# A change to a kernel

A Trainium2 kernel in raw Bass for eight cores. Each change is traced through the code before it is run; then its result is given, and at the end why.

## The inputs

From the reference program:

~~~python
kernel_name = 'mk_adj_preln_d4_adj_r2_ec4d1a'
~~~

The reference program's inputs, by name, type and shape, before any split over the cores:

~~~text
x: float32 [8, 1024, 128]
adj: int32 [8, 1024, 1024]
nodemask: float32 [8, 1024]
L0_gnn_weight: float32 [3, 128, 128]
L0_gnn_w_ih: float32 [384, 128]
L0_gnn_w_hh: float32 [384, 128]
L0_gnn_b_ih: float32 [384]
L0_gnn_b_hh: float32 [384]
L1_gnn_Wq: float32 [128, 128]
L1_gnn_Wk: float32 [128, 128]
L1_gnn_Wv: float32 [128, 128]
L1_gnn_Wo: float32 [128, 128]
L1_gnn_bo: float32 [128]
L2_gnn_W: float32 [128, 128]
L2_gnn_a: float32 [256, 1]
L3_gnn_W: float32 [128, 128]
L3_gnn_a: float32 [256, 1]
~~~

## The kernel

This version passes the check below. Parts that the changes do not touch are left out, as marked.

~~~python
from contextlib import ExitStack
from itertools import zip_longest
import concourse.bass as bass
from concourse import mybir
F32, BF16, F16, I32 = mybir.dt.float32, mybir.dt.bfloat16, mybir.dt.float16, mybir.dt.int32
ACT = mybir.ActivationFunctionType
ALU = mybir.AluOpType
P = 128
G, N, D = 8, 1024, 128
T = N // P
HALF = N // 2
TH = T // 2
LAYERS = 3
HEADS, HD = 8, 16
PAIRS = HEADS // 2
SLOT = 32
PARTS = 3
Q_BLOCKS = (0, 0, 1)
K_BLOCKS = (1, 0, 0)
ROWS = HD * len(Q_BLOCKS)
TOPS = 2
GROUP = P // 2
REST = HD * 2 * (PAIRS - 1)
# ... lines 24 to 26 left out
LAG = T // 2
UNIT_STEPS = T * PAIRS + LAG
AHEAD = 3
SLOPE = 0.2
EPS = 1e-5
NO_EDGE = -float(2 ** 100)
# ... lines 33 to 45 left out
PROBS = 16
OW = 132
GRU_COLS = {"ident": P, "wih_t": 3 * D, "w0_t": LAYERS * D, "whh_t": 3 * D, "bih": 3, "bhh": 3}
LATE_COLS = {"gat_wt": 2 * D, "gat_a": 4, "gat_arep": 4 * P, "wq": P + REST, "wk": P + REST, "wv": D, "wo": D,
             "wo_last": 2 * D, "bo": D, "slot_sum": P, "row_parts": 3}
def columns_of(tile, widths):
    at = 0
    for width in widths.values():
        yield tile[:, at:at + width]
        at += width
def build(nc, x, adj, adj_t, nodemask, gru_pack, late_pack, gat_w, out):
    with ExitStack() as ctx:
        def sb(name, shape, dt=F32):
            return ctx.enter_context(nc.sbuf_tensor(name, shape, dt))
        def sem(name):
            return ctx.enter_context(nc.semaphore(name))
        gru_s = sb("gru_s", [P, sum(GRU_COLS.values())])
        late_s = sb("late_s", [P, sum(LATE_COLS.values())])
        ident_s, wih_s, w0t_s, whh_s, bih_s, bhh_s = columns_of(gru_s, GRU_COLS)
        w0t_s = w0t_s.rearrange("p (l d) -> p l d", l=LAYERS)
        gwt_s, ga_s, garep_s, wq_s, wk_s, wv_s, wo_s, wo_last_s, bo_s, slotsum_s, rowparts_s = columns_of(late_s, LATE_COLS)
# ... lines 67 to 74 left out
        identb_s = sb("identb_s", [P, P], BF16)
        minus_s = sb("minus_s", [PARTS, P], BF16)
        alone_col = sb("alone_col", [P, T], BF16)
        alone_row = sb("alone_row", [1, N], BF16)
        top_parts = sb("top_parts", [P, T, PARTS], BF16)
        top_row = sb("top_row", [PARTS, N], BF16)
        mask_s = sb("mask_s", [P, T])
# ... lines 82 to 87 stand in the diff
        top_units = sb("top_units", [TOPS, N], F16)
        rowsq = sb("rowsq", [P, 2])
        bound = sb("bound", [P, 2])
        grow = sb("grow", [P, 2])
        product = sb("product", [P, 1])
        shrink = sb("shrink", [P, 1])
        hsum = sb("hsum", [P, 2])
        vsum = sb("vsum", [1, HEADS, HD])
        vrest = sb("vrest", [1, HEADS, HD])
        vparts = sb("vparts", [1, PARTS, HEADS, SLOT], BF16)
        vsum_rows = sb("vsum_rows", [PARTS, HEADS, SLOT], BF16)
# ... lines 99 to 104 stand in the diff
        hT = sb("hT", [P, N])
        stats = sb("stats", [P, T, 6])
        mv = sb("mv", [P, T, 2])
        rstd = sb("rstd", [P, T])
        var = sb("var", [P, T])
        minus_half = sb("minus_half", [P, T])
        h_parts = sb("h_parts", [P, 2, N], F16)
        work = sb("work", [P, PROBS, HALF])
        q_rows = sb("q_rows", [P, PAIRS, N], F16)
        k_rows = sb("k_rows", [P, PAIRS, N], F16)
        qp = sb("qp", [P, 2, N], F16)
        kp = sb("kp", [P, 2, N], F16)
        vp = sb("vp", [P, T, HEADS, SLOT])
        rowmax = sb("rowmax", [P, PAIRS, 2 * T])
        maxrest = sb("maxrest", [P, 2, 2 * TH])
        maxpart = sb("maxpart", [P, 2, 2 * TOPS * TH], F16)
        maxrow = sb("maxrow", [2 * TOPS * TH, 2, P], F16)
        pvs = stage[:, 2:4, :].rearrange("p a (b n) -> p (a b) n", b=2).bitcast(F32)
        rl = stage[:, 4, 0:HALF].bitcast(F32)
        first_hi = stage[:, 5, :].bitcast(F16).rearrange("p (i n) -> p i n", i=4)
# ... lines 125 to 131 left out
        psum = ctx.enter_context(nc.psum_tensor("banks", [P, 8, HALF], F32))
        halves = (slice(0, HALF), slice(HALF, N))
        quarters = (slice(0, HALF // 2), slice(HALF // 2, HALF))
        def two_banks(k):
            return psum[:, k:k + 2, :].rearrange("p a b -> p (a b)")
        workn = work[:, :, :].rearrange("p (a b) n -> p a (b n)", b=2)
        h_hi, h_lo = (h_parts[:, p, :] for p in range(2))
        wfold_s = q_rows[:, 0:LAYERS, 0:2 * 3 * D].bitcast(F32)
        result = ctxn[:, 0:2, :].rearrange("p a n -> p (a n)")
        aggT, rT, zT, tT, nT, wT, zhT = (workn[:, k, :] for k in range(1, 8))
        hs = workn[:, 5, :]
        ctx_all = xn[:, :, :].rearrange("p t d -> p (t d)")
        squares = q_rows[:, PAIRS - 1, 0:4 * (P + REST)].bitcast(F32).rearrange("p (k c) -> p k c", k=2)
        f1row = qp[:, :, :].rearrange("p a n -> p (a n)").bitcast(F32)
        qmask_s, kmask_s, kunit_s = (rowparts_s[:, i:i + 1] for i in range(3))
        w_rows = {0: wq_s, 1: wk_s}
        gy, gp = work[:, 0:YBUFS, :], work[:, YBUFS:YBUFS + GBUFS, :]
        gup, gexp = work[:, 12:14, :], work[:, 14:16, :]
# ... lines 150 to 152 left out
        f1_bank, f2_bank = (4, 7), (5, 6)
        last_sums, spread = 7, (4, 5, 6, 7)
        def score_bank(u):
            return (4, 7)[u % 2] if u < T else (4, 7, 5, 6)[u % 4]
        def sums(k, half):
            b = (bank_b, bank_a)[half][k][0]
            return psum[:, b:b + 2, 0:2 * OW].rearrange("p b (t c) -> p b t c", c=OW)
# ... lines 160 to 166 stand in the diff
                 "hs_ready hnat_ready hi_ready lo_ready agg_ready aggT_ready hn_ready r_ready "
# ... lines 168 to 174 stand in the diff
                 "gpv_step gout_ready elu_out result_ready mask_in divided ctx_in rcp_ready spread_ready last_divided wo_ready gfold_ready").split()
        S = {n: sem(n) for n in names}
        stage_in = [sem(f"stage_in{k}") for k in range(STAGES)]
        stage_used = [sem(f"stage_used{k}") for k in range(STAGES)]
        max_in = [sem(f"max_in{u}") for u in range(UNITS)]
        def row_uses(unit):
            hp, half = divmod(unit, 2)
            return [("row", unit, hp, half * TH + i, a) for i in range(TH) for a in range(2)]
        lead_uses = row_uses(0) + [("max", 0)] + row_uses(1)[:AHEAD]
        step_uses = row_uses(1)[AHEAD:]
        for unit in range(2, UNITS):
            rows = row_uses(unit)
            step_uses += rows[:1] + [("max", unit - 1)] + rows[1:]
        step_uses += [("max", UNITS - 1)] + [("sum", hp) for hp in range(PAIRS - 1)]
        slot_order = lead_uses + step_uses + [("sum", PAIRS - 1), ("wo",)]
        slot_at = {u: n for n, u in enumerate(slot_order)}
        def slot_bank(n):
            return 2 * (n % 2)
        def streams(step):
            at = [(half, *divmod(step - half * LAG, T)) for half in range(2)]
            return [(half, hp, kt) for half, hp, kt in at if step >= half * LAG and hp < PAIRS]
        jobs = [(step, half, hp, kt, a) for step in range(UNIT_STEPS) for a in (0, 1) for half, hp, kt in streams(step)]
# ... lines 197 to 203 stand in the diff
        ROW_LOADS = 2 * (len(Q_BLOCKS) + len(K_BLOCKS))
        def rows_of(eng, keys, part):
            blocks, src, dst = ((Q_BLOCKS, qp, q_rows), (K_BLOCKS, kp, k_rows))[keys]
            eng.wait_ge(S[("part1_ready", "part2_ready")[part]], 2 * (keys + 1))
            for n, p in enumerate(blocks):
                if p == part:
                    for a in range(2):
                        eng.dma_start(dst[a * GROUP + n * HD:a * GROUP + (n + 1) * HD, 1:PAIRS, :],
                                      src[a * REST // 2:(a + 1) * REST // 2, part, :]).then_inc(S["rows_in"], 16)
        @block.sync
        def _(sp):
            sp.dma_start(xs[:, :, :], x).then_inc(x_in, 16)
            for dst, src in gru_loads:
                sp.dma_start(dst, src).then_inc(gru_in, 16)
            for n in range(2 * T):
                k, t = n % STAGES, n % T
                if n == T:
                    for dst, src in late_loads:
                        sp.dma_start(dst, src).then_inc(late_in, 16)
                if n >= STAGES:
# ... lines 224 to 229 stand in the diff
                    sp.dma_start(k_rows[a * GROUP + ROWS:a * GROUP + ROWS + TOPS, hp, :], top_units[:, :]).then_inc(S["units_in"], 16)
            def contexts(hp):
                sp.wait_ge(S["divided"], hp + 1)
                for j in range(4):
                    row = (2 * hp + j % 2) * HD
                    sp.dma_start(ctx_all[row:row + HD, halves[j // 2]], ctxn[SLOT * j:SLOT * j + HD, hp, :]).then_inc(S["ctx_in"], 16)
            def maxima_in(unit):
                hp, half = divmod(unit, 2)
                sp.wait_ge(S["maxrow_ready"], unit + 1)
                for a in range(2):
                    row = a * GROUP + ROWS
                    sp.dma_start(q_rows[row:row + TOPS, hp, halves[half]],
                                 maxrow[a * TOPS * TH:(a + 1) * TOPS * TH, unit % 2, :]).then_inc(max_in[unit], 16)
            for p in range(2):
                for keys in range(2):
                    rows_of(sp, keys, p)
            maxima_in(0)
            sp.wait_ge(S["vsum_cut"], PARTS + 1)
            sp.dma_start(vsum_rows[:, :, :], vparts[:, :, :, :]).then_inc(S["vsum_in"], 16)
            for unit in range(1, UNITS):
                maxima_in(unit)
            for hp in range(PAIRS - 1):
                contexts(hp)
            for h in range(2):
                sp.wait_ge(S["result_ready"], h + 1)
                sp.dma_start(out[:, h * TH:(h + 1) * TH, :],
                             result[:, halves[h]].rearrange("p (t d) -> p t d", t=TH)).then_inc(stored, 16)
            sp.wait_ge(stored, 2 * 16)
        @block.gpsimd
        def _(pool):
# ... lines 260 to 266 left out
            pool.memset(qp[:, 0, 0:HALF], 1.0).then_inc(filled_s, 1)
            pool.memset(minus_half[:], -0.5).then_inc(filled_s, 1)
            pool.memset(vp[:, :, :, :], 0.0).then_inc(filled_s, 1)
            pool.wait_ge(filled_s, 3)
            pool.memset(vp[:, :, :, HD:HD + 1], 1.0).then_inc(filled_s, 1)
            pool.memset(wh[:, :, D:OW], 1.0).then_inc(filled_s, 1)
# ... lines 273 to 276 left out
            pool.memset(ones_b[:], 1.0).then_inc(filled_s, 1)
            pool.memset(all_but_one[:], 1.0 - N).then_inc(filled_s, 1)
# ... lines 279 to 282 left out
            pool.memset(vparts[:, 0, :, HD:HD + 1], float(N)).then_inc(filled_s, 1)
            pool.memset(hsum[:], 0.0).then_inc(filled_s, 1)
            pool.wait_ge(filled_s, FILLS)
            for n in range(T, 2 * T):
                k, t = n % STAGES, n % T
                pool.wait_ge(stage_in[k], 16 * (n // STAGES + 1))
                pool.tensor_scalar(noedge_t[:, t, :], stage[:, k, :], 0.0, NO_EDGE, ALU.is_le, ALU.mult
                                   ).then_inc(noedge_t_ready, 1)
# ... lines 291 to 295 left out
            pool.tensor_scalar(product[:], grow[:, 0:1], grow[:, 1:2], HD ** 0.5, ALU.mult, ALU.mult).then_inc(S["product_ready"], 1)
            deviations(0, 1)
            pool.wait_ge(S["vsum_saved"], 1)
            first, second, third = (vparts[:, p, :, 0:HD] for p in range(PARTS))
            pool.tensor_copy(first, vsum[:]).then_inc(S["vsum_cut"], 1)
            pool.wait_ge(S["vsum_cut"], 1)
            pool.tensor_tensor(vrest[:], vsum[:], first, ALU.subtract).then_inc(S["vsum_cut"], 1)
            pool.wait_ge(S["vsum_cut"], 2)
            pool.tensor_copy(second, vrest[:]).then_inc(S["vsum_cut"], 1)
            pool.wait_ge(S["vsum_cut"], 3)
            pool.tensor_tensor(third, vrest[:], second, ALU.subtract).then_inc(S["vsum_cut"], 1)
# ... lines 307 to 313 left out
        def _(dve):
# ... lines 315 to 330 left out
            def normalise_steps(h, summed=False):
# ... lines 332 to 350 left out
                for t in ts:
                    v.tensor_scalar(xn[:, t, :], xs[:, t, :], mv[:, t, 0:1], rstd[:, t:t + 1],
                                    ALU.subtract, ALU.mult).then_inc(S["norm_ready"], 1)
# ... lines 354 to 360 left out
            for h in range(2):
                dve.wait_ge(S["norm_ready"], TH * (h + 1))
                v.tensor_scalar(hs[:, halves[h]], flat(xn, h), 0.0, H_SCALE, ALU.max, ALU.mult).then_inc(S["hs_ready"], 1)
            dve.wait_ge(gru_in, 16 * len(gru_loads))
            v.tensor_tensor(brz_s[:], bih_s[:], bhh_s[:], ALU.add).then_inc(consts_ready, 1)
            dve.wait_ge(consts_ready, 1)
            v.tensor_scalar(nbz_s[:], brz_s[:, 1:2], -1.0, None, ALU.mult).then_inc(consts_ready, 1)
            for t in range(T):
                dve.wait_ge(stage_in[t], 16)
                v.tensor_scalar(edge01[:, t, :], stage[:, t, :], 0.0, None, ALU.not_equal).then_inc(edge_ready, 1)
                if t == 0:
                    for h in range(2):
                        dve.wait_ge(S["hi_ready"], h + 1)
                        v.tensor_tensor(h_lo[:, halves[h]], hs[:, halves[h]], h_hi[:, halves[h]], ALU.subtract
                                        ).then_inc(S["lo_ready"], 1)
            def no_edges(*ts):
                for t in ts:
                    v.tensor_scalar(noedge[:, t, :], stage[:, t, :], 0.0, NO_EDGE, ALU.is_le, ALU.mult
                                    ).then_inc(stage_used[t], 1)
            no_edges(*range(0, 4))
            v.tensor_copy(identb_s[:], ident_s[:]).then_inc(consts_ready, 1)
            v.tensor_copy(identh_s[:], ident_s[:]).then_inc(consts_ready, 1)
            v.tensor_scalar(minus_ident[:], ident_s[:], -1.0, None, ALU.mult).then_inc(consts_ready, 1)
            for l in range(LAYERS):
                for h in range(2):
                    c = halves[h]
                    if l:
# ... lines 388 to 400 stand in the diff
                    dve.wait_ge(S["hn_ready"], 2 * l + h + 1)
                    link(v.scalar_tensor_tensor(out=tT[:, c], in0=psum[:, h, :], scalar=bhh_s[:, 2:3], in1=rT[:, c],
                                                op0=ALU.add, op1=ALU.mult))
                    dve.wait_ge(S["n_ready"], 2 * l + h + 1)
                    v.tensor_tensor(tT[:, c], psum[:, 2 + h, :], tT[:, c], ALU.add).then_inc(S["t_ready"], 1)
                    dve.wait_ge(S["zT_ready"], 2 * l + h + 1)
                    link(v.tensor_tensor(zhT[:, c], zT[:, c], hT[:, c], ALU.mult))
                    dve.wait_ge(S["nT_ready"], 2 * l + h + 1)
                    dve.wait_ge(S["wT_ready"], 2 * l + h + 1)
                    link(v.tensor_tensor(tT[:, c], nT[:, c], wT[:, c], ALU.mult))
                    v.tensor_tensor(hT[:, c], tT[:, c], zhT[:, c], ALU.add).then_inc(S["h_ready"], 1)
            for h in range(2):
                dve.wait_ge(S["back_ready"], h + 1)
                link(v.tensor_tensor(flat(xs, h), psum[:, h, :], flat(xs, h), ALU.add))
            normalise(0, 1)
            for i, (keys, h, bank) in enumerate(FIRST_ROWS):
                dve.wait_ge(S["first_hi_ready"], i + 1)
                v.scalar_tensor_tensor(out=(q_rows, k_rows)[keys][:, 0, halves[h]], in0=first_hi[:, i, :], scalar=(qmask_s, kmask_s)[keys],
                                       in1=psum[:, bank, :], op0=ALU.mult, op1=ALU.add).then_inc(S["rows0_ready"], 1)
            for t in range(T):
                dve.wait_ge(stage_used[t], 1)
            def empty(use):
                n, kind = slot_at[use], use[0]
                bank = slot_bank(n)
                dve.wait_ge(S["slot_ready"], n + 1)
                if kind == "row":
                    _, unit, hp, t, a = use
                    if n >= 2:
                        dve.wait_ge(S["slot_free"], n - 1)
                    v.tensor_tensor_reduce(junk[:, n % 2, :], two_banks(bank), noedge[:, t, :], 1.0, LOWEST,
# ... lines 431 to 440 left out
                elif kind == "sum":
# ... lines 442 to 445 left out
                    v.tensor_tensor(ctxn[:, hp, :], pvs[:, hp, :], rl[:], ALU.mult).then_inc(S["slot_free"], 1)
                    dve.wait_ge(S["slot_free"], n + 1)
                    dve.sem_inc(S["divided"], 1)
            def last_contexts():
# ... lines 450 to 455 left out
                def divide(i):
                    c = slice(i * P, (i + 1) * P)
                    dve.wait_ge(S["spread_ready"], i + 1)
                    v.tensor_tensor(ctxn[:, hp, c], pvs[:, hp, c], psum[:, spread[i], 0:P], ALU.mult).then_inc(S["last_divided"], 1)
# ... lines 460 to 471 left out
            def cut_maxima(unit):
                hp, half = divmod(unit, 2)
                tops = rowmax[:, hp, :].rearrange("p (a t) -> p a t", a=2)[:, :, half * TH:(half + 1) * TH]
                rest = maxrest[:, unit % 2, :].rearrange("p (a t) -> p a t", a=2)
# ... lines 476 to 479 left out
                v.scalar_tensor_tensor(out=parts[:, :, 1, :], in0=parts[:, :, 0, :], scalar=-TOP_UNIT, in1=rest,
                                       op0=ALU.mult, op1=ALU.add).then_inc(S["maxpart_ready"], 1)
            dve.wait_ge(noedge_t_ready, T)
# ... lines 483 to 497 left out
            for k in range(2):
# ... lines 499 to 501 left out
                def maxima(half):
                    c = slice(half * TH, (half + 1) * TH)
                    part = [top_parts[:, c, p] for p in range(PARTS)]
                    dve.wait_ge(S["rowmax_done"], k * T + (half + 1) * TH)
                    dve.wait_ge(S["fcol_saved"], WH_BANKS * (k + 1))
                    v.tensor_scalar(gm[:, c], mf2[:, c], SLOPE, None, ALU.mult).then_inc(S["small"], 1)
# ... lines 508 to 514 left out
                    v.tensor_tensor(part[2], gx[:, c], part[1], ALU.subtract).then_inc(S["top_ready"], 1)
# ... lines 516 to 564 left out
                for u in range(STEPS):
# ... lines 566 to 572 left out
                    elif u == T + 4:
                        for _ in range(3 if k == 0 else 2):
                            next(first_half, None)
                    elif u in (T + 5, T + 6):
                        next(first_half, None)
                for _ in first_half:
                    pass
                next_norm = normalise_steps(0) if k == 0 else iter(())
                for _ in range(NORM_FIRST):
                    next(next_norm, None)
                for _ in zip_longest(next_norm, epilogue_steps(1)):
                    pass
                if k == 0:
                    normalise(1)
        @block.scalar
        def _(act):
            a = nc.scalar
# ... lines 590 to 597 stand in the diff
            turn_in(0)
            act.wait_ge(wfold_psum, 1)
            for l in range(LAYERS):
                a.copy(wfold_s[:, l, :], psum[:, 4 + l, 0:3 * D]).then_inc(wfold_ready, 1)
            act.wait_ge(consts_ready, 2)
            for l in range(LAYERS):
                if l:
                    for h in range(2):
                        act.wait_ge(S["hnat_ready"], 2 * (l - 1) + h + 1)
                        a.activation(h_hi[:, halves[h]], psum[:, h, :], ACT.Copy, scale=H_SCALE).then_inc(S["hi_ready"], 1)
                for h in range(2):
                    c = halves[h]
                    act.wait_ge(S["agg_ready"], 2 * l + h + 1)
                    a.activation(aggT[:, c], psum[:, 2 + h, :], ACT.Copy, scale=1.0 / H_SCALE).then_inc(S["aggT_ready"], 1)
                    act.wait_ge(S["r_ready"], 2 * l + h + 1)
                    a.activation(rT[:, c], psum[:, 4 + h, :], ACT.Sigmoid, bias=brz_s[:, 0:1]).then_inc(S["rT_ready"], 1)
                    act.wait_ge(S["z_ready"], 2 * l + h + 1)
                    a.activation(zT[:, c], psum[:, 6 + h, :], ACT.Sigmoid, bias=brz_s[:, 1:2]).then_inc(S["zT_ready"], 1)
                    a.activation(wT[:, c], psum[:, 6 + h, :], ACT.Sigmoid, bias=nbz_s[:], scale=-1.0).then_inc(S["wT_ready"], 1)
                    act.wait_ge(S["t_ready"], 2 * l + h + 1)
                    a.activation(nT[:, c], tT[:, c], ACT.Tanh, bias=bih_s[:, 2:3]).then_inc(S["nT_ready"], 1)
            act.wait_ge(S["sumsq_psum"], 1)
            a.activation(bound[:], psum[:, 4, 0:2], ACT.Copy, scale=float(P * 2 ** -20)).then_inc(S["sumsq_saved"], 1)
            act.wait_ge(folded, 1)
            for k in range(2):
                a.activation(warep_s[:, k, 0, :], psum[:, 6 + k, 0:P], ACT.Copy, scale=1.0 - SLOPE).then_inc(S["gfold_ready"], 1)
                a.copy(warep_s[:, k, 1, :], psum[:, 6 + k, P:2 * P]).then_inc(S["gfold_ready"], 1)
                a.activation(gw_s[:, k, D:D + 2], psum[:, 6 + k, 2 * P:2 * P + 2], ACT.Copy, scale=1.0 - SLOPE
                             ).then_inc(S["gfold_ready"], 1)
                a.activation(gw_s[:, k, D + 2:D + 3], psum[:, 6 + k, 2 * P + 1:2 * P + 2], ACT.Copy, scale=SLOPE
                             ).then_inc(S["gfold_ready"], 1)
            act.wait_ge(S["grow_ready"], 1)
            for keys in range(2):
                a.activation(w_rows[keys], w_rows[keys], ACT.Copy, scale=grow[:, keys:keys + 1]).then_inc(S["weights_grown"], 1)
# ... lines 632 to 644 stand in the diff
                if keys:
# ... lines 646 to 659 stand in the diff
                act.wait_ge(S["pv_done"], hp * T + half * LAG + T)
                a.copy(pvs[rows, hp, :], psum[rows, 7, :]).then_inc(S["pair_saved"], 1)
            act.wait_ge(S["shrink_ready"], 1)
            for n, (step, half, hp, kt, _) in enumerate(jobs):
                act.wait_ge(S["score_ready"], n + 1)
                if n >= PROBS:
                    act.wait_ge(S["pv_done"], jobs[n - PROBS][0] + 1)
                a.activation(work[:, n % PROBS, :], psum[:, 4 + n % 3, :], ACT.Exp, scale=shrink[:]).then_inc(S["prob_ready"], 1)
                if step >= 2 and n == first_job[step] + 1:
                    for unit in unit_ends(step - 2):
# ... lines 670 to 672 left out
            a.copy(alone_row[:], psum[0:1, 7, :].bitcast(BF16)).then_inc(S["alone_saved"], 1)
            for k in range(2):
                turn_in(2 + k, bank_a[k], (0, 1) if k == 0 else (1,))
                def projected(b):
                    tiles = slice(b * PER_BANK, min((b + 1) * PER_BANK, T))
                    n = tiles.stop - tiles.start
                    return tiles, psum[:, wh_banks[k][b], 0:n * WEXT].rearrange("p (t c) -> p t c", c=WEXT)
                def columns(b):
                    act.wait_ge(S["wh_psum"], WH_BANKS * k + b + 1)
                    tiles, o = projected(b)
                    a.copy(fcol[:, tiles, :], o[:, :, D:WEXT]).then_inc(S["fcol_saved"], 1)
                def states(b):
                    tiles, o = projected(b)
                    a.copy(wh[:, tiles, 0:D], o[:, :, 0:D]).then_inc(S["wh_ready"], 1)
                for h in range(2):
                    act.wait_ge(S["f1_psum"], 2 * k + h + 1)
                    a.copy(f1row[:, halves[h]], psum[:, f1_bank[h], :]).then_inc(S["f1_ready"], 1)
# ... lines 690 to 729 left out
        def _(pe):
            mm = nc.tensor.matmul
# ... lines 732 to 749 left out
            def natural(l, h):
                pe.wait_ge(S["h_ready"], 2 * (l - 1) + h + 1)
                for t in range(TH):
                    last = nc.tensor.transpose(psum[:, h, t * P:(t + 1) * P],
                                               hT[:, (h * TH + t) * P:(h * TH + t + 1) * P], ident_s[:])
                return last
# ... lines 756 to 758 left out
            def aggregate(l, sources, targets):
                for m, ready in ((h_hi, "hi_ready"), (h_lo, "lo_ready")):
                    for s in sources:
# ... lines 762 to 764 left out
                        for h in targets:
                            last = mm(psum[:, 2 + h, :], m[:, s * P:(s + 1) * P], edge01[:, s, halves[h]],
                                      start=(m is h_hi and s == 0), stop=(m is h_lo and s == T - 1))
                return last
            def input_gates(l, h):
                c = halves[h]
                pe.wait_ge(S["lo_ready"], 2 * l + h + 1)
                mm(psum[:, h, :], whh_s[:, 2 * D:3 * D], hT[:, c], start=True, stop=True).then_inc(S["hn_ready"], 1)
                pe.wait_ge(S["aggT_ready"], 2 * l + h + 1)
                mm(psum[:, 4 + h, :], wfold_s[:, l, 0:D], aggT[:, c], start=False, stop=True).then_inc(S["r_ready"], 1)
                mm(psum[:, 2 + h, :], wfold_s[:, l, 2 * D:3 * D], aggT[:, c], start=True, stop=True).then_inc(S["n_ready"], 1)
                mm(psum[:, 6 + h, :], wfold_s[:, l, D:2 * D], aggT[:, c], start=False, stop=True).then_inc(S["z_ready"], 1)
            for l in range(LAYERS):
                if l == 0:
                    pe.wait_ge(wfold_ready, LAYERS)
                    for h in range(2):
                        pe.wait_ge(S["hT_ready"], h + 1)
# ... lines 782 to 784 left out
                    rest = (T - 1,)
                else:
                    natural(l, 0).then_inc(S["hnat_ready"], 1)
                    state_gates(0)
                    aggregate(l, tiles_of(0), (0, 1))
                    natural(l, 1).then_inc(S["hnat_ready"], 1)
                    state_gates(1)
                    rest = tiles_of(1)
                for h in range(2):
                    aggregate(l, rest, (h,)).then_inc(S["agg_ready"], 1)
                    input_gates(l, h)
            pe.wait_ge(S["rT_ready"], 2 * (LAYERS - 1) + 1)
# ... lines 797 to 816 stand in the diff
                if before:
                    pe.wait_ge(S["slot_free"], before[-1] + 1)
            def row_half(use, h):
                _, unit, hp, t, a = use
                rows = slice(a * GROUP, a * GROUP + ROWS)
                return mm(psum[:, slot_bank(slot_at[use]) + h, :], q_rows[rows, hp, t * P:(t + 1) * P],
                          k_rows[rows, hp, halves[h]], start=True, stop=True)
            def fill(use):
                n, kind = slot_at[use], use[0]
                bank = slot_bank(n)
                slots_free(n)
                if kind == "row":
                    for h in range(2):
                        last = row_half(use, h)
                elif kind == "max":
                    pe.wait_ge(S["maxpart_ready"], use[1] + 1)
                    last = nc.tensor.transpose(psum[0:2 * TOPS * TH, bank, :].bitcast(F16)[:, 0:P],
                                               maxpart[:, use[1] % 2, :], identh_s[:])
                elif kind == "sum":
                    pe.wait_ge(S["pair_saved"], 2 * use[1] + 2)
                    last = mm(psum[:, bank, :], slotsum_s[:], pvs[:, use[1], :], start=True, stop=True)
                last.then_inc(S["slot_ready"], 1)
            def project():
                rows = (PAIRS - 1) * 2 * HD
                for use in slot_order[-2:]:
                    slots_free(slot_at[use])
                pe.wait_ge(S["ctx_in"], 16 * 4 * (PAIRS - 1))
                for t in range(T):
                    mm(psum[:, t % TH, t // TH * P:(t // TH + 1) * P], ctx_all[0:rows, t * P:(t + 1) * P], wo_s[0:rows, :],
                       start=(t < TH), stop=False, skip_group_check=True)
            def project_last():
                hp = PAIRS - 1
                pe.wait_ge(S["pair_saved"], UNITS)
                for i in range(TH):
                    last = mm(psum[:, last_sums, 4 * i:4 * (i + 1)], pvs[:, hp, i * P:(i + 1) * P], slotsum_s[:, 0:P:SLOT],
                              start=True, stop=True)
                last.then_inc(S["slot_ready"], 1)
                pe.wait_ge(S["rcp_ready"], 1)
                for i in range(TH):
                    mm(psum[:, spread[i], 0:P], rl[:, i * P:(i + 1) * P], ident_s[:],
                       start=True, stop=True).then_inc(S["spread_ready"], 1)
                for i in range(TH):
                    pe.wait_ge(S["last_divided"], i + 1)
                    for h in range(2):
# ... lines 861 to 883 stand in the diff
                ns = range(first_job[step], first_job[step + 1])
                for n in ns:
                    _, half, hp, kt, a = jobs[n]
                    if kt == 0:
# ... lines 888 to 938 stand in the diff
                for turn in range(2):
                    rows = []
                    while todo and not rows:
                        if todo[0][0] == "sum" and step < T * todo[0][1] + LAG + T + 2:
                            break
                        use = todo.pop(0)
                        if use[0] == "row":
                            rows.append(use)
                        else:
                            fill(use)
                            if use[0] == "sum":
# ... lines 950 to 975 stand in the diff
                last = nc.tensor.transpose(psum[0:1, 7, :].bitcast(BF16)[:, t * P:(t + 1) * P], alone_col[:, t:t + 1], identb_s[:])
            last.then_inc(S["alone_psum"], 1)
            keep_warm(WARM_NORM, 4)
            for k in range(2):
                a_banks = bank_a[k]
                def less_rows(bank, rows):
                    return mm(psum[:, bank, :], minus_s[0:rows.shape[0], :], rows, start=False, stop=True, skip_group_check=True)
                def columns_of(f, bank, h):
                    return mm(psum[:, bank, :], warep_s[:, k, f, :], hT[:, halves[h]], start=True, stop=(f == 1), skip_group_check=True)
                def f2_of(h):
                    pe.wait_ge(S["hT_ready"], 2 * (2 + k) + h + 1)
                    columns_of(1, f2_bank[h], h).then_inc(S["f2_ready"], 1)
                def f1_of(h):
                    pe.wait_ge(S["alone_saved"], 1)
                    columns_of(0, f1_bank[h], h)
                    less_rows(f1_bank[h], alone_row[:, halves[h]]).then_inc(S["f1_psum"], 1)
# ... lines 992 to 1013 left out
                def gat_scores(u):
# ... lines 1015 to 1027 left out
                    less_rows(b, top_row[:, halves[half]]).then_inc(S["gscore_ready"], 1)
# ... lines 1029 to 1057 left out
def kernel(x, adj, nodemask, L0_gnn_weight, L0_gnn_w_ih, L0_gnn_w_hh, L0_gnn_b_ih, L0_gnn_b_hh,
# ... lines 1059 to 1062 left out
    def by_row(w):
# ... lines 1064 to 1066 left out
        rest = pairs[:, 1:].transpose(0, 2, 3, 1)
# ... lines 1068 to 1115 left out
~~~

## The check

Each version is built for the chip and then run in the instruction-level simulator with its race detector on. The run must end, and the outputs must be finite and agree with the reference within bounds. A version can fail by a data race, a semaphore race, a deadlock, NaN or inf, wrong values, a read of memory that it has not written, or a refusal by the build. The simulator fills memory that was never written with NaN and refuses most reads of bytes that still belong to an earlier tile. The race detector takes semaphore waits and drains, with what follows from them, as order. Queue order serves between TensorE's matmuls and transposes, except in the row-tile case below; on another engine it does not order a compute instruction's write after an earlier compute instruction's read, whatever the distance. It also counts as data races, when nothing orders them, two engines on one PSUM bank and 32-partition quadrant, reads included; two matmuls from different row tiles of one tiling mode into one bank and quadrant; and two Pool instructions in which different Q7 cores both read or both write the same 16 partitions, the cores being counted from each operand's start partition. A wait on an engine's compute instruction covers its earlier compute instructions. Most reads of SBUF or PSUM bytes last written under another tensor's name are refused, padding included.

## Change 1, to the kernel above

~~~diff
--- before.py
+++ after.py
@@ -82,6 +82,7 @@
         ones_s = sb("ones_s", [P, P])
         identh_s = sb("identh_s", [P, P], F16)
         minus_ident = sb("minus_ident", [P, P], F16)
+        minus_lows = sb("minus_lows", [P, P], F16)
         ones_b = sb("ones_b", [P, PARTS], BF16)
         all_but_one = sb("all_but_one", [PARTS, 1])
         lone = sb("lone", [PARTS, N], BF16)
@@ -99,6 +100,7 @@
         edge01 = sb("edge01", [P, T, N], F16)
         noedge = sb("noedge", [P, T, N], BF16)
         noedge_t = sb("noedge_t", [P, T, N], BF16)
+        crossed = sb("crossed", [P, T, HALF], BF16)
         stage = sb("stage", [P, STAGES, N], I32)
         xs = sb("xs", [P, T, D])
         xn = sb("xn", [P, T, D])
@@ -160,7 +162,7 @@
         gru_in, late_in = sem("gru_in"), sem("late_in")
         consts_ready, filled_s, folded, wfold_psum, wfold_ready = (
             sem(n) for n in ("consts_ready", "filled", "folded", "wfold_psum", "wfold_ready"))
-        CONSTS, FILLS = 5, 14
+        CONSTS, FILLS = 6, 14
         edge_ready, noedge_t_ready = sem("edge_ready"), sem("noedge_t_ready")
         x_in, stored = sem("x_in"), sem("stored")
         names = ("chain var_ready rstd_ready norm_ready turned hT_ready "
@@ -168,7 +170,7 @@
                  "n_ready z_ready rT_ready zT_ready wT_ready t_ready nT_ready h_ready back_ready "
                  "rowsq_ready sumsq_psum sumsq_saved bounded grow_ready product_ready shrink_ready weights_grown units_in "
                  "first_ready first_hi_ready rows0_ready proj_ready part1_ready rest_ready part2_ready rows_in maxpart_ready maxrow_ready rowmax_done "
-                 "lone_psum lone_ready vsum_psum vsum_saved vsum_cut vsum_in "
+                 "later_low later_rows hsum_ready crossed_in lone_psum lone_ready vsum_psum vsum_saved vsum_cut vsum_in "
                  "slot_ready slot_free v_psum v_ready score_ready prob_ready pv_done pair_saved "
                  "wh_psum wh_ready f2_ready f1_psum f1_ready fcol_saved alone_ready alone_psum alone_saved "
                  "small less_one top_ready top_psum toprow_ready gscore_ready relu_ready arg_ready gprob_ready "
@@ -197,7 +199,9 @@
         first_job = [sum(1 for j in jobs if j[0] < step) for step in range(UNIT_STEPS + 1)]
         def unit_ends(step):
             return [2 * hp + half for half, hp, kt in streams(step) if kt == T - 1]
-        FIRST_ROWS = ((0, 0, 0), (1, 0, 2), (1, 1, 1), (0, 1, 3))
+        FIRST_ROWS = ((0, 0, 0), (1, 0, 2), (1, 1, 1))
+        LATER_ROWS = 4
+        rest_bank = ((5, 6), (7, 4))
         block = ctx.enter_context(nc.Block())
         gru_loads = [(gru_s[:], gru_pack)]
         late_loads = [(late_s[:], late_pack), (gw_s[:, :, 0:D], gat_w)]
@@ -224,6 +228,10 @@
                     sp.wait_ge(stage_used[k], 1)
                 sp.dma_start(stage[:, k, :], (adj, adj_t)[n // T][t * P:(t + 1) * P, :]).then_inc(stage_in[k], 16)
             sp.dma_start(mask_s[:, :], nodemask).then_inc(S["mask_in"], 16)
+            sp.wait_ge(noedge_t_ready, T)
+            for r in range(2):
+                sp.dma_start(crossed[(1 - r) * GROUP:(2 - r) * GROUP, :, :], noedge_t[r * GROUP:(r + 1) * GROUP, :, HALF:N]
+                             ).then_inc(S["crossed_in"], 16)
             sp.wait_ge(filled_s, FILLS)
             for a in range(2):
                 for hp in range(1, PAIRS):
@@ -388,13 +396,13 @@
                         dve.wait_ge(S["hi_ready"], 2 * l + h + 1)
                         v.scalar_tensor_tensor(out=h_lo[:, c], in0=psum[:, h, :], scalar=H_SCALE, in1=h_hi[:, c],
                                                op0=ALU.mult, op1=ALU.subtract).then_inc(S["lo_ready"], 1)
-                if l:
-                    no_edges(*range(2 + 2 * l, 4 + 2 * l))
                 if l == 1:
+                    no_edges(*range(4, T))
                     dve.wait_ge(late_in, 16 * len(late_loads))
                     for keys in range(2):
                         v.tensor_tensor_reduce(squares[:, keys, :], w_rows[keys], w_rows[keys], 1.0, 0.0, ALU.mult, ALU.add,
                                                rowsq[:, keys:keys + 1]).then_inc(S["rowsq_ready"], 1)
+                    v.tensor_scalar(minus_lows[:], ident_s[:], qmask_s, None, ALU.mult).then_inc(consts_ready, 1)
                 for h in range(2):
                     c = halves[h]
                     dve.wait_ge(S["rT_ready"], 2 * l + h + 1)
@@ -590,8 +598,7 @@
             def turn_in(k, banks=(0, 1), hs=(0, 1)):
                 for h in hs:
                     act.wait_ge(S["turned"], 2 * k + h + 1)
-                    a.activation(hT[:, h * HALF:(h + 1) * HALF], psum[:, banks[h], :], ACT.Relu,
-                                 accum_out=hsum[:, h:h + 1] if k == 1 else None).then_inc(S["hT_ready"], 1)
+                    a.activation(hT[:, h * HALF:(h + 1) * HALF], psum[:, banks[h], :], ACT.Relu).then_inc(S["hT_ready"], 1)
             for h in range(2):
                 act.wait_ge(S["hs_ready"], h + 1)
                 a.copy(h_hi[:, halves[h]], hs[:, halves[h]]).then_inc(S["hi_ready"], 1)
@@ -632,13 +639,13 @@
             act.wait_ge(filled_s, FILLS)
             for h in range(2):
                 act.wait_ge(S["lone_psum"], h + 1)
-                a.activation(lone[:, halves[h]], psum[0:PARTS, 4 + h, :], ACT.Relu, scale=1.0 / NO_EDGE, bias=all_but_one[:]
+                a.activation(lone[:, halves[h]], psum[0:PARTS, 5 - h, :], ACT.Relu, scale=1.0 / NO_EDGE, bias=all_but_one[:]
                              ).then_inc(S["lone_ready"], 1)
             turn_in(1)
             def part(keys, h, p):
                 out = (qp, kp)[keys][0:REST, p, halves[h]]
                 act.wait_ge(S[("proj_ready", "rest_ready")[p]], 2 * keys + h + 1)
-                a.copy(out, psum[0:REST, 4 + 2 * keys + h, :]).then_inc(S[("part1_ready", "part2_ready")[p]], 1)
+                a.copy(out, psum[0:REST, rest_bank[keys][h], :]).then_inc(S[("part1_ready", "part2_ready")[p]], 1)
             act.wait_ge(noedge_t_ready, T)
             for i, (keys, h, bank) in enumerate(FIRST_ROWS):
                 act.wait_ge(S["first_ready"], i + 1)
@@ -646,14 +653,23 @@
                     a.activation(first_hi[:, i, :], psum[:, bank, :], ACT.Identity, bias=kunit_s).then_inc(S["first_hi_ready"], 1)
                 else:
                     a.copy(first_hi[:, i, :], psum[:, bank, :]).then_inc(S["first_hi_ready"], 1)
-            for p in range(2):
-                for keys in range(2):
-                    for h in range(2):
-                        part(keys, h, p)
+            n = len(FIRST_ROWS)
+            act.wait_ge(S["first_ready"], n + 1)
+            a.copy(first_hi[:, n, :], psum[:, LATER_ROWS, :]).then_inc(S["first_hi_ready"], 1)
+            act.wait_ge(S["later_low"], 1)
+            a.copy(q_rows[:, 0, halves[1]], psum[:, LATER_ROWS, :]).then_inc(S["later_rows"], 1)
+            for keys in range(2):
+                for h in range(2):
+                    part(keys, h, 0)
+            for h in range(2):
+                a.activation(workn[:, h, 0:HALF], hT[:, halves[h]], ACT.Copy, accum_out=hsum[:, h:h + 1]).then_inc(S["hsum_ready"], 1)
+            for keys in range(2):
+                for h in range(2):
+                    part(keys, h, 1)
             act.wait_ge(S["v_psum"], 2)
-            a.copy(vp[:, :, :, 0:HD], two_banks(4).rearrange("p (t h d) -> p t h d", t=T, h=HEADS)).then_inc(S["v_ready"], 1)
+            a.copy(vp[:, :, :, 0:HD], two_banks(5).rearrange("p (t h d) -> p t h d", t=T, h=HEADS)).then_inc(S["v_ready"], 1)
             act.wait_ge(S["vsum_psum"], 1)
-            a.copy(vsum[:], psum[0:1, 6, 0:D].rearrange("p (h d) -> p h d", h=HEADS)).then_inc(S["vsum_saved"], 1)
+            a.copy(vsum[:], psum[0:1, 7, 0:D].rearrange("p (h d) -> p h d", h=HEADS)).then_inc(S["vsum_saved"], 1)
             def save(unit):
                 hp, half = divmod(unit, 2)
                 rows = slice(half * GROUP, (half + 1) * GROUP)
@@ -797,20 +813,22 @@
             pe.wait_ge(S["rowsq_ready"], 2)
             pe.wait_ge(filled_s, FILLS)
             mm(psum[:, 4, 0:2], ones_s[:], rowsq[:], start=True, stop=True).then_inc(S["sumsq_psum"], 1)
-            for h in range(2):
-                natural(LAYERS, h).then_inc(S["back_ready"], 1)
+            def lone_rows(h):
+                for t in range(T):
+                    pe.wait_ge(noedge_t_ready, t + 1)
+                    last = mm(psum[0:PARTS, 5 - h, :], ones_b[:], noedge_t[:, t, halves[h]], start=(t == 0), stop=(t == T - 1))
+                last.then_inc(S["lone_psum"], 1)
+            natural(LAYERS, 0).then_inc(S["back_ready"], 1)
+            pe.wait_ge(S["rT_ready"], 2 * LAYERS)
+            lone_rows(0)
+            natural(LAYERS, 1).then_inc(S["back_ready"], 1)
             pe.wait_ge(late_in, 16 * len(late_loads))
             for k in range(2):
                 mm(psum[:, 6 + k, 0:2 * P], gwt_s[:, k, :], garep_s[:, k, :, :].rearrange("p c n -> p (c n)"), start=True, stop=True)
                 last = mm(psum[:, 6 + k, 2 * P:2 * P + 2], gwt_s[:, k, :], ga_s[:, k, :], start=True, stop=True)
             last.then_inc(folded, 1)
             pe.wait_ge(S["sumsq_saved"], 1)
-            pe.wait_ge(S["rT_ready"], 2 * LAYERS)
-            pe.wait_ge(noedge_t_ready, T)
-            for h in range(2):
-                for t in range(T):
-                    last = mm(psum[0:PARTS, 4 + h, :], ones_b[:], noedge_t[:, t, halves[h]], start=(t == 0), stop=(t == T - 1))
-                last.then_inc(S["lone_psum"], 1)
+            lone_rows(1)
             turn_out(1)
             def slots_free(n):
                 before = [m for m in range(n) if slot_bank(m) == slot_bank(n)]
@@ -861,23 +879,27 @@
                         last = mm(psum[:, i, h * P:(h + 1) * P], ctxn[:, hp, i * P:(i + 1) * P], wo_last_s[:, h, :],
                                   start=False, stop=True, skip_group_check=True)
                     last.then_inc(S["wo_ready"], 1)
-            def values():
-                for h in range(2):
-                    for t in range(TH):
-                        last = mm(psum[:, 4 + h, t * P:(t + 1) * P], hT[:, (h * TH + t) * P:(h * TH + t + 1) * P],
-                                  wv_s[:], start=True, stop=True)
-                    last.then_inc(S["v_psum"], 1)
+            def values(h):
+                pe.wait_ge(S["part2_ready"], 2)
+                for t in range(TH):
+                    last = mm(psum[:, 5 + h, t * P:(t + 1) * P], hT[:, (h * TH + t) * P:(h * TH + t + 1) * P],
+                              wv_s[:], start=True, stop=True)
+                last.then_inc(S["v_psum"], 1)
             def mask(n):
                 _, half, hp, kt, a = jobs[n]
                 if n >= 3:
                     pe.wait_ge(S["prob_ready"], n - 2)
-                mm(psum[:, 4 + n % 3, :], identb_s[:], noedge_t[:, kt, halves[half]], start=True, stop=False)
+                for r in range(2):
+                    rows, cols = slice(r * GROUP, (r + 1) * GROUP), slice((r ^ half) * GROUP, ((r ^ half) + 1) * GROUP)
+                    edges = (noedge_t[rows, kt, halves[0]], crossed[rows, kt, :])[half]
+                    mm(psum[cols, 4 + n % 3, :], identb_s[rows, rows], edges, start=True, stop=False, skip_group_check=True)
             def score(n):
                 _, half, hp, kt, a = jobs[n]
                 rows = slice(a * GROUP, a * GROUP + ROWS + TOPS)
                 mm(psum[:, 4 + n % 3, :], k_rows[rows, hp, kt * P:(kt + 1) * P], q_rows[rows, hp, halves[half]],
-                   start=False, stop=True).then_inc(S["score_ready"], 1)
-            def context(step):
+                   start=False, stop=True, skip_group_check=True).then_inc(S["score_ready"], 1)
+            def context(step, part):
+                cols = quarters[part]
                 pe.wait_ge(S["prob_ready"], first_job[step + 1])
                 if step == 0:
                     pe.wait_ge(S["vsum_in"], 16)
@@ -888,51 +910,79 @@
                         if hp:
                             pe.wait_ge(S["pair_saved"], 2 * hp + half - 1)
                         j = 2 * half + a
-                        mm(psum[SLOT * j:SLOT * (j + 1), 7, :], vsum_rows[:, 2 * hp + a, :], lone[:, halves[half]], start=True, stop=False)
+                        mm(psum[SLOT * j:SLOT * (j + 1), 7, cols], vsum_rows[:, 2 * hp + a, :], lone[:, halves[half]][:, cols],
+                           start=True, stop=False, skip_group_check=True)
                 for n in ns:
                     _, half, hp, kt, a = jobs[n]
                     j = 2 * half + a
-                    last = mm(psum[SLOT * j:SLOT * (j + 1), 7, :], vp[:, kt, 2 * hp + a, :], work[:, n % PROBS, :],
-                              start=False, stop=(kt == T - 1))
-                last.then_inc(S["pv_done"], 1)
+                    last = mm(psum[SLOT * j:SLOT * (j + 1), 7, cols], vp[:, kt, 2 * hp + a, :], work[:, n % PROBS, cols],
+                              start=False, stop=(kt == T - 1), skip_group_check=True)
+                if part:
+                    last.then_inc(S["pv_done"], 1)
             pe.wait_ge(S["weights_grown"], 2)
             for i, (keys, h, bank) in enumerate(FIRST_ROWS):
                 pe.wait_ge(S["hT_ready"], 2 + h + 1)
                 mm(psum[:, bank, :], w_rows[keys][:, 0:P], hT[:, halves[h]], start=True, stop=True).then_inc(S["first_ready"], 1)
             pe.wait_ge(S["lone_ready"], 2)
             pe.wait_ge(S["gfold_ready"], 2 * 4)
-            for keys in range(2):
+            mm(psum[:, LATER_ROWS, :], w_rows[0][:, 0:P], hT[:, halves[1]], start=True, stop=False, skip_group_check=True
+               ).then_inc(S["first_ready"], 1)
+            pe.wait_ge(consts_ready, CONSTS)
+            def later_low():
+                n = len(FIRST_ROWS)
+                pe.wait_ge(S["first_hi_ready"], n + 1)
+                mm(psum[:, LATER_ROWS, :], minus_lows[:], first_hi[:, n, :], start=False, stop=True, skip_group_check=True
+                   ).then_inc(S["later_low"], 1)
+            def project_rest(keys, h):
+                if (keys, h) == (1, 1):
+                    pe.wait_ge(S["later_rows"], 1)
+                mm(psum[0:REST, rest_bank[keys][h], :], w_rows[keys][:, P:P + REST], hT[:, halves[h]], start=True, stop=False,
+                   skip_group_check=True).then_inc(S["proj_ready"], 1)
+            def rest_low(keys):
                 for h in range(2):
-                    mm(psum[0:REST, 4 + 2 * keys + h, :], w_rows[keys][:, P:P + REST], hT[:, halves[h]], start=True, stop=False,
-                       skip_group_check=True).then_inc(S["proj_ready"], 1)
-            pe.wait_ge(consts_ready, CONSTS)
-            pe.wait_ge(S["rows0_ready"], 3)
-            def rest(keys, h):
-                pe.wait_ge(S["part1_ready"], 2 * keys + h + 1)
-                mm(psum[0:REST, 4 + 2 * keys + h, :], minus_ident[0:REST, 0:REST], (qp, kp)[keys][0:REST, 0, halves[h]],
-                   start=False, stop=True, skip_group_check=True).then_inc(S["rest_ready"], 1)
+                    pe.wait_ge(S["part1_ready"], 2 * keys + h + 1)
+                    mm(psum[0:REST, rest_bank[keys][h], :], minus_ident[0:REST, 0:REST], (qp, kp)[keys][0:REST, 0, halves[h]],
+                       start=False, stop=True, skip_group_check=True).then_inc(S["rest_ready"], 1)
             def value_sums():
                 pe.wait_ge(S["part2_ready"], 3)
+                pe.wait_ge(S["hsum_ready"], 2)
                 for h in range(2):
-                    last = mm(psum[0:1, 6, 0:D], hsum[:, h:h + 1], wv_s[:], start=(h == 0), stop=(h == 1))
+                    last = mm(psum[0:1, 7, 0:D], hsum[:, h:h + 1], wv_s[:], start=(h == 0), stop=(h == 1))
                 last.then_inc(S["vsum_psum"], 1)
-            def all_values():
-                pe.wait_ge(S["part2_ready"], 2)
-                values()
-            between = {1: lambda: rest(0, 0), 2: lambda: rest(0, 1), 3: lambda: rest(1, 0), 4: lambda: rest(1, 1),
-                       6: all_values, 7: value_sums}
-            for i, use in enumerate(lead_uses):
-                if i == 1:
-                    pe.wait_ge(S["rows0_ready"], 4)
-                fill(use)
-                if i in between:
-                    between[i]()
+            rows = iter(lead_uses)
+            def next_row():
+                fill(next(rows))
+            pe.wait_ge(S["rows0_ready"], len(FIRST_ROWS))
+            next_row()
+            next_row()
+            later_low()
+            project_rest(0, 0)
+            next_row()
+            project_rest(0, 1)
+            next_row()
+            project_rest(1, 0)
+            next_row()
+            project_rest(1, 1)
+            next_row()
+            rest_low(0)
+            next_row()
+            next_row()
+            rest_low(1)
+            next_row()
+            next_row()
+            values(0)
+            next_row()
+            values(1)
+            next_row()
+            value_sums()
             pe.wait_ge(S["v_ready"], 1)
             pe.wait_ge(S["vsum_saved"], 1)
             keep_warm(WARM_SCORES, 7)
             todo = list(step_uses)
             for step in range(UNIT_STEPS):
                 for half, hp, kt in streams(step):
+                    if kt == 0 and half and not hp:
+                        pe.wait_ge(S["crossed_in"], 16 * 2)
                     if kt == 0:
                         pe.wait_ge(max_in[2 * hp + half], 16 * 2)
                 ns = list(range(first_job[step], first_job[step + 1]))
@@ -950,26 +1000,26 @@
                                 break
                     a = 1 - rows[0][4] if rows else turn
                     now = [n for n in ns if jobs[n][4] == a]
-                    order_now = now
-                    for n in order_now:
+                    if rows and rows[0] == row_uses(2)[0]:
+                        pe.wait_ge(S["rows_in"], 16 * ROW_LOADS)
+                        pe.wait_ge(S["units_in"], 16 * 2 * (PAIRS - 1))
+                    for n in now:
                         mask(n)
                     if rows:
-                        if rows[0] == row_uses(2)[0]:
-                            pe.wait_ge(S["rows_in"], 16 * ROW_LOADS)
-                            pe.wait_ge(S["units_in"], 16 * 2 * (PAIRS - 1))
                         slots_free(slot_at[rows[0]])
                     for h in range(2):
                         if rows:
                             last = row_half(rows[0], h)
-                        if h < len(order_now):
-                            score(order_now[h])
+                        if h < len(now):
+                            score(now[h])
                     if rows:
                         last.then_inc(S["slot_ready"], 1)
-                if step:
-                    context(step - 1)
+                    if step:
+                        context(step - 1, turn)
                 if step == UNIT_STEPS - 1:
                     project()
-            context(UNIT_STEPS - 1)
+            for part in range(2):
+                context(UNIT_STEPS - 1, part)
             project_last()
             pe.wait_ge(S["alone_ready"], 1)
             for t in range(T):
~~~

### Trace

1. Hunks in order.
 - New SBUF: `minus_lows` [P,P] F16 (256 B a partition) and `crossed` [P,T,HALF] BF16 (8192 B). CONSTS 5→6. New semaphores `later_low later_rows hsum_ready crossed_in`.
 - FIRST_ROWS drops to three; LATER_ROWS is bank 4; `rest_bank` is ((5,6),(7,4)).
 - SP: two DMAs fill `crossed`.
 - DVE: `no_edges(4..7)` all at l == 1; `minus_lows` is built.
 - ACT: `turn_in` loses its accumulator; lone banks are 5-h; the first-row, part and hsum order is new; v is read from banks 5,6 and vsum from bank 7.
 - PE: `lone_rows` is split; `values`, `mask`, `context` and the lead sequence are reworked.

2. Space: the growth is 8448 B. Several declarations and aliases (`ctxn`, `junk`, `wh`) are in omitted lines, so the total cannot be formed.

3. `minus_lows`: DVE increments `consts_ready` to 6 after the late_in wait, so `qmask_s` is loaded. PE waits `consts_ready, CONSTS` before `later_low`. The product adds diag(qmask)·first_hi, the same sum as DVE's `in0*scalar + in1`. A CONSTS wait in omitted lines cannot be seen.

4. `no_edges(*range(4, T))` at l == 1: SP's late loads go out at n == T before its stage_used wait, so DVE's following late_in wait has no cycle. Second-pass load n = 12 waits stage_used[4], which now comes no later than before.

5. `crossed`: r=0 sends noedge_t rows 0:64 to crossed rows 64:128; r=1 sends rows 64:128 to 0:64. Every byte is written, after noedge_t_ready reaches T. PE waits crossed_in 32 at the first half-1 job (step LAG = 4), before its masks. No NaN is read.

6. `lone_rows(0)` in bank 5: is the layer-2 h=1 sigmoid still reading it? `wait_ge(S["rT_ready"], 2 * LAYERS)` closes that. `lone_rows(1)` in bank 4 follows `sumsq_saved`. Folding into banks 6,7 follows `natural(LAYERS, 1)`, whose h_ready 6 implies DVE waited for wT_ready 6. Pool's noedge_t work does not depend on either natural call, so there is no cycle.

7. First rows. Banks 0, 2 and 1 are read by ACT, then by DVE under first_hi_ready 1..3; PE waits rows0_ready 3 before slot 0. LATER_ROWS goes to bank 4 after lone_ready 2. ACT copies it at first_ready 4; PE adds to it after first_hi_ready 4; ACT copies q_rows after later_low. Unit 1's first row is lead use 10, after `project_rest(1, 1)` waited for later_rows.

8. Rest banks: 5 is freed by lone_ready, 6 and 7 by gfold_ready 8, 4 by later_rows. proj_ready runs 1..4 in the order (0,0),(0,1),(1,0),(1,1), which matches ACT; rest_ready does too. `values` takes banks 5,6 after part2_ready 2; `value_sums` takes bank 7 after part2_ready 3. `next_row` is called 2+1+1+1+1+2+2+1+1 = 12 times, against 8+1+3 = 12 lead uses.

9. hsum: ACT reads hT, which it wrote in `turn_in(1)`. Does anything order that read? PE waited hT_ready 4 before issuing first_ready 3, and ACT waited for that, so yes. Its scratch is work[:,0] and work[:,2]. The aggT readers finished before z_ready 6, which ACT waited for. The later Exp into work[:,0] follows vsum_psum, which follows hsum_ready 2.

10. `mask(n)`, half 0: rows 0:64→partitions 0:64 and 64:128→64:128. Half 1: rows 0:64→64:128 and 64:128→0:64, with `crossed` swapped to match. The edges land on the right partitions. The two matmuls of a mask come from different row tiles but write different quadrants. Jobs n and n+1 use different banks. Job n+3 returns to job n's bank, perhaps from the other row tile, but waits prob_ready n+1, whose Exp followed that bank's score.

11. Mask then score in one bank: score uses 50 rows at a*64 and writes 128 columns, a 64×128 shape against the mask's 64×64. Mask r=1 and score a=0 do touch quadrants 2,3 from different row tiles, but not in one tiling mode, which is what the check names. Some doubt remains, since the Trainium skill does not say how the array treats that change of mode.

12. `context(step, part)`: cols is 0:256 for part 0 and 256:512 for part 1, both inside bank 7. At kt == 0 both parts issue `mm(psum[SLOT*j:SLOT*(j+1), 7, cols], ..., start=True, stop=False, skip_group_check=True)`. Is the second start harmless to the first part? The PSUM page of the Trainium skill states that a first matmul clears the written bits of the whole 2 KiB bank in the quadrants it writes, whichever columns it names, while the data stays.

13. By hand for hp=0, half=0, a=0 (j=0, partitions 0:32):
 - Step 1, turn 0 runs context(0,0): lone·vsum starts cols 0:256, then the kt=0 product adds. Bits of 0:256 are set.
 - Step 1, turn 1 runs context(0,1): start=True on 256:512 clears every bit of bank 7 in quadrant 0, those of 0:256 included. Lone and kt=0 then set 256:512 only.
 - Step 2, turn 0 runs context(1,0): kt=1, start=False on 0:256. The bits are clear, so it overwrites, losing lone·vsum and all of kt=0.
 - kt=2..7 then add normally. Cols 256:512 are complete.
 The same happens for every hp, half and a.

14. Could the simulator clear only the named columns? `project()` starts each of banks 0..3 only on columns 0:P (t < TH) and writes P:2P with start=False. Row and sum uses left those bits set, so the old code needs the bank-wide clear to give right values. The model therefore covers this case.

15. Effect: in the first 256 nodes of each half, numerator and denominator both lose one of eight key tiles. For a node with no edges the uniform sum kept in `lone` is lost as well. The denominator generally still holds seven tiles, so the quotient is generally finite but wrong: attention over 896 of 1024 keys for half the nodes.

16. pv_done counts only after part 1, so save's waits still cover both parts. The moved rows_in/units_in waits depend on SP loads already in line. No hang is found.

17. Ranking: the bits cleared by part 1's start are certain on every schedule and raise no error. The mask/score row-tile pairing is only a residual doubt, and space cannot be totalled. The forecast is finite, wrong attention outputs.

Verdict before the run: it gives wrong values (chance of passing: 5 in 100).

### Result

The version produced NaN or inf.

~~~text
NonfiniteError: stage has 6016 nonfinite elements, 9.1796875%
~~~

## Trying a fix

Step 13 found it. The 6016 elements at 9.1796875% are of 65536, the size of `rl`, likely the operand named: 94 nodes times two heads times 32 rows, whose denominators lost `lone` or their only key tile. The second part's lone matmul must not clear again.

~~~diff
--- before.py
+++ after.py
@@ -912,5 +912,5 @@
                         j = 2 * half + a
                         mm(psum[SLOT * j:SLOT * (j + 1), 7, cols], vsum_rows[:, 2 * hp + a, :], lone[:, halves[half]][:, cols],
-                           start=True, stop=False, skip_group_check=True)
+                           start=(part == 0), stop=False, skip_group_check=True)
                 for n in ns:
                     _, half, hp, kt, a = jobs[n]
~~~

Part 0's start clears bank 7 in the quadrant, and its matmuls set bits only on columns 0:256. Part 1's lone matmul then finds 256:512 clear and overwrites there, so both parts keep `lone` and all eight key tiles. No count or space changes. What remains is a fault in later steps that the inf hid; the trace gives it little weight. Chance of passing: 87 in 100.

The patched version passed the check.

The pass confirms that the two parts can share one start; the patched version was not run on a chip. The patch cures the fault. It adds no wait and gives up no overlap and no part of the change. One lone matmul over all 512 columns before part 0 would serve too. That `rl` is the operand named, and with it the reading as 94 nodes, rests on left-out lines (`pvs[:, hp, :]` has the same size and also lies in `stage`), and the new mask and `crossed` lines were not tested alone.

## Why change 1 failed

The PSUM page of the Trainium skill gives the rule, measured on trn2: a starting matmul clears the written bits of its whole bank in the quadrants it writes, so a chip would be harmed too. Before the change, one start covered all 512 columns of bank 7 in each head's quadrant, and every later product there added to it.

The trace in hindsight. Steps 12 to 14 reached the cause; step 15 went wrong on its effect. It wrote that "The denominator generally still holds seven tiles, so the quotient is generally finite but wrong", one sentence after noting that a node with no edges loses its `lone` sum. For such a node all eight tiles give zero, so the seven remaining tiles are still zero.

What was assumed is that every node has an edge in tiles 1 to 7. The printed code argues against relying on that: `lone` is nonzero only when all N entries are no-edge (`bias=all_but_one[:]`, filled with `1.0 - N`), and the kernel spends matmuls on that case. The line with `pvs[:, hp, :], rl[:], ALU.mult` multiplies by what is likely the reciprocal of the denominator, and the check tests finiteness. "Generally" was too weak a ground, since one such node is enough. Step 17 repeated the error as "finite, wrong attention outputs".

The mask and score shapes that step 11 doubted stand unchanged in the patched version, which passed with the race detector on; that settles nothing about the chip.

To carry over. When a change splits an accumulation group by columns within one PSUM bank and quadrant, a part may not start with a clear while another part there that has already begun still has products to add. If the parts interleave, let only the first matmul there start. If a term is lost, follow the row that depended on it alone through the division before choosing between wrong values and NaN or inf.
